# A change to a kernel

A Trainium2 kernel in Tile. Each change is traced through the code before it is run; then its result is given, and at the end why.

## The inputs

From the reference program:

~~~python
kernel_name = 'mk_xattn_ffn_d2_seqx_r4_85f874'
~~~

The reference program's inputs, by name, type and shape:

~~~text
x: float32 [8, 100, 512]
ctx_512: float32 [8, 361, 128]
L0_xattn_Wq: float32 [512, 512]
L0_xattn_Wkv_expand: float32 [1024, 128]
L0_xattn_Wout: float32 [512, 512]
L0_ffn_Wg: float32 [8, 512]
L0_ffn_W1: float32 [8, 352, 512]
L0_ffn_W2: float32 [8, 352, 512]
L0_ffn_W3: float32 [8, 512, 352]
L1_xattn_Wq: float32 [2048, 512]
L1_xattn_w_kc_q: float32 [16, 128, 384]
L1_xattn_w_kc_kv: float32 [16, 128, 128]
L1_xattn_W_qr: float32 [16, 384, 64]
L1_xattn_W_kr: float32 [16, 128, 64]
L1_xattn_Wo: float32 [512, 2048]
L1_ffn_w_gate_up: float32 [2816, 512]
L1_ffn_w_down: float32 [512, 1408]
~~~

## The kernel

This version passes the check below. Parts that the changes do not touch are left out, as marked.

~~~python
import math
from contextlib import ExitStack
import numpy as np
import concourse.bass as bass
import concourse.tile as tile
from concourse import mybir
from concourse.bass import ds, ts
from concourse.masks import make_identity
from concourse._compat import with_exitstack
F32 = mybir.dt.float32
BF16 = mybir.dt.bfloat16
I32 = mybir.dt.int32
AF = mybir.ActivationFunctionType
ALU = mybir.AluOpType
AX = mybir.AxisListType
P = 128
B, S, D = 8, 100, 512
N = B * S
L, DC = 361, 128
KC = D // P
NT = (N + P - 1) // P
ROWS = [min(P, N - t * P) for t in range(NT)]
HALF = N // 2
NH0, HD0 = 16, 32
NE, HE = 8, 352
CAP = 256
W = D + 4
NR = NT * P
HCH = [(0, 128), (128, 128), (256, 96)]
NH1, R1, CQ = 16, 64, 384
LC, LP = 3, 121
NI = 1408
OT, IT = 2 * NI // P, NI // P
LN_EPS = 1e-5
QMAX, QEPS = 127.0, 1e-8
RND = 1.5 * 2.0**23
NEG = -1e30
# ... lines 38 to 45 left out
):
    nc = tc.nc
    def open_pool(name, bufs=1, side="left"):
        guard = tc.tile_pool(name=name, bufs=bufs, side=side)
        pool = guard.__enter__()
        return pool, lambda: guard.__exit__(None, None, None)
    psum = ctx.enter_context(tc.tile_pool(name="psum", bufs=8, space=bass.MemoryType.PSUM))
    keep = ctx.enter_context(tc.tile_pool(name="keep", bufs=1))
    small = ctx.enter_context(tc.tile_pool(name="small", bufs=4))
    rows = ctx.enter_context(tc.tile_pool(name="rows", bufs=2))
    def bank(dtype=F32):
        cols = 512 if dtype == F32 else 1024
        return psum.tile([P, cols], dtype, tag="bank", name="bank")
    turn = [0]
    def evacuate(dst, src):
        turn[0] += 1
        if turn[0] % 2:
            nc.vector.tensor_copy(dst, src)
        else:
            nc.scalar.copy(dst, src)
    ident = keep.tile([P, P], F32, tag="ident", name="ident")
    make_identity(nc, ident)
    ident_bf = keep.tile([P, P], BF16, tag="ident_bf", name="ident_bf")
    nc.vector.tensor_copy(ident_bf, ident)
    ln_eps = keep.tile([P, 1], F32, tag="ln_eps", name="ln_eps")
    nc.vector.memset(ln_eps, LN_EPS)
    SB = NE * CAP // P
# ... lines 73 to 75 left out
    xs = [keep.tile([P, D], F32, tag=f"x{t}", name=f"x{t}") for t in range(NT)]
    def layernorm(t, xn=None):
        r = ROWS[t]
        stats = small.tile([P, 6], F32, tag="stats", name="stats")
        nc.vector.bn_stats(stats[:r], xs[t][:r])
        mv = small.tile([P, 2], F32, tag="mv", name="mv")
        nc.vector.bn_aggr(mv[:r], stats[:r])
        sd = small.tile([P, 1], F32, tag="sd", name="sd")
        nc.scalar.activation(sd[:r], mv[:r, 1:2], AF.Sqrt, bias=ln_eps[:r])
        rstd = small.tile([P, 1], F32, tag="rstd", name="rstd")
        nc.vector.reciprocal(rstd[:r], sd[:r])
        if xn is None:
            xn = rows.tile([P, D], F32, tag="xn", name="xn")
        nc.vector.tensor_scalar(
            xn[:r], xs[t][:r], mv[:r, 0:1], rstd[:r], ALU.subtract, ALU.mult
        )
        return xn
    def layernorm_transposed(xnT):
        for t, r in enumerate(ROWS):
            xn = layernorm(t)
            pt = bank().rearrange("p (c q) -> p c q", c=KC)
            for c in range(KC):
                nc.tensor.transpose(pt[:, c, :r], xn[:r, ts(c, P)], ident[:r, :r])
            evacuate(xnT[:, :, ds(t * P, r)], pt[:, :, :r])
    def quantise(v, q, scale, tmp, r, n):
        amax = small.tile([P, 1], F32, tag="amax", name="amax")
        nc.vector.tensor_reduce(amax[:r], v, AX.X, ALU.max, apply_absolute_value=True)
        nc.vector.tensor_scalar(scale, amax[:r], 1.0 / QMAX, QEPS, ALU.mult, ALU.max)
        inv = small.tile([P, 1], F32, tag="inv", name="inv")
        nc.vector.reciprocal(inv[:r], scale)
        nc.vector.tensor_scalar(tmp, v, inv[:r], RND, ALU.mult, ALU.add)
        nc.vector.tensor_scalar(q, tmp, RND, None, ALU.subtract)
    fold, close_fold = open_pool("fold", side="right")
    ate, close_ate = open_pool("attn0_early", side="right")
    at, close_at = open_pool("attn0")
    atw, close_atw = open_pool("attn0w", bufs=2)
    zeros = at.tile([P, D], F32, tag="zeros", name="zeros")
    nc.gpsimd.memset(zeros, 0.0)
    nobody = at.tile([P, SB, W - D], F32, tag="nobody", name="nobody")
    nc.gpsimd.memset(nobody, 0.0)
    nc.gpsimd.iota(
        nobody[:, :, 3].rearrange("p (e i) -> p e i", e=NE), pattern=[[0, NE], [P, CAP // P]],
        base=NR, channel_multiplier=1, allow_small_or_imprecise_dtypes=True,
    )
    ctx0 = ate.tile([P, B, S], F32, tag="ctx0", name="ctx0")
    wkv_sb = ate.tile([P, 2 * D], F32, tag="wkv", name="wkv_sb")
    wq_sb = ate.tile([P, KC, D], F32, tag="wq", name="wq_sb")
    xnT = ate.tile([P, KC, N], F32, tag="xnT", name="xnT0")
    wout_sb = at.tile([P, KC, D], F32, tag="wout", name="wout_sb")
    def load_x(t):
        nc.sync.dma_start(xs[t][: ROWS[t]], x[ds(t * P, ROWS[t]), :])
    load_x(0)
    nc.sync.dma_start(wkv_sb[:, :D], wkv0[:, :D])
    nc.sync.dma_start(ctx0[:, : B // 2], ctx_t[:, : B // 2, 0:S])
    load_x(1)
    nc.sync.dma_start(wq_sb, wq0.rearrange("(c p) o -> p c o", p=P))
    load_x(2)
    load_x(3)
    nc.sync.dma_start(wkv_sb[:, D:], wkv0[:, D:])
    nc.sync.dma_start(ctx0[:, B // 2 :], ctx_t[:, B // 2 :, 0:S])
    for t in range(4, NT):
        load_x(t)
    nc.sync.dma_start(wout_sb, wout0.rearrange("(c p) o -> p c o", p=P))
    slots_in = x_slot[1 : 1 + NE * CAP, :].rearrange("(n p) d -> p n d", p=P)
    nc.sync.dma_start(slots_in[:, :, :D], zeros.unsqueeze(1).to_broadcast([P, SB, D]))
# ... lines 141 to 145 left out
    mask = at.tile([S, 4, S], BF16, tag="mask", name="mask")
# ... lines 147 to 151 left out
    kT = at.tile([P, KC, N], F32, tag="kT", name="kT")
    oT = at.tile([P, KC, N], F32, tag="oT", name="oT")
    mv0 = at.tile([P, NT, 2], F32, tag="mv0", name="mv0")
    nc.gpsimd.memset(mv0, 1.0)
    sd0 = at.tile([P, NT], F32, tag="sd0", name="sd0")
    rstd0 = at.tile([P, NT], F32, tag="rstd0", name="rstd0")
    mvs = keep.tile([P, NT, 2], F32, tag="mvs", name="mvs")
# ... lines 159 to 163 left out
    def keys(h, o0=0, o1=KC):
        for o in range(o0, o1):
            pk = bank()
            nc.tensor.matmul(
                pk[:, :HALF], wkv_sb[:, ts(o, P)],
                ctx0[:, ds(h * 4, 4), :], start=True, stop=True,
            )
            nc.scalar.copy(kT[:, o, ts(h, HALF)], pk[:, :HALF])
    def token_stats(mvs, t0, t1):
        for t in range(t0, t1):
            r = ROWS[t]
            stats = small.tile([P, 6], F32, tag="stats", name="stats")
            nc.vector.bn_stats(stats[:r], xs[t][:r])
            nc.vector.bn_aggr(mvs[:r, t, :], stats[:r])
    def token_scales(mvs, sds, rstds, t0, t1):
        nc.scalar.activation(sds[:, t0:t1], mvs[:, t0:t1, 1], AF.Sqrt, bias=ln_eps)
        nc.vector.reciprocal(rstds[:, t0:t1], sds[:, t0:t1])
    def token_norm(t):
        r = ROWS[t]
        xn = ate.tile([P, D], F32, tag="xn0", name=f"xn0_{t}", bufs=NT)
        nc.vector.tensor_scalar(
            xn[:r], xs[t][:r], mv0[:r, t, 0:1], rstd0[:r, t : t + 1], ALU.subtract, ALU.mult
        )
        return xn
    def token_columns(t, xn):
        r = ROWS[t]
        pt = bank().rearrange("p (c q) -> p c q", c=KC)
        for c in range(KC):
            nc.tensor.transpose(pt[:, c, :r], xn[:r, ts(c, P)], ident[:r, :r])
        nc.scalar.copy(xnT[:, :, ds(t * P, r)], pt[:, :, :r])
    def queries0(b, n, parts=(0, 1)):
        per = 4 // n
        if parts[0] == 0:
            qT = atw.tile([P, KC, n * S], F32, tag=f"qT{n}", name=f"qT{b}")
# ... lines 198 to 213 left out
    def context_values(b):
        pv = bank()
        nc.tensor.matmul(pv[:S], ctx0[:, b, :], wkv_sb[:, D:], start=True, stop=True)
        v = atw.tile([S, D], F32, tag="v", name=f"v{b}", bufs=4)
        nc.scalar.copy(v, pv[:S])
        return v
    def attn0_scores(b, qT):
# ... lines 221 to 233 left out
        s = atw.tile([S, NH0, S], F32, tag="s", name=f"s{b}")
        mx = atw.tile([S, NH0], F32, tag="mx", name="mx")
        sm = atw.tile([S, NH0], F32, tag="sm", name="sm")
        return sc, s, mx, sm
    def less_max(sc, s, mx, j):
        rows4 = sc[j][:S, : 4 * S].rearrange("p (g k) -> p g k", g=4)
        nc.vector.tensor_reduce(mx[:, ts(j, 4)], rows4, AX.X, ALU.max)
        nc.vector.tensor_tensor(
            s[:, ts(j, 4), :], rows4,
            mx[:, ts(j, 4)].unsqueeze(2).to_broadcast([S, 4, S]), ALU.subtract,
        )
    def exponentials(s, half):
        nc.scalar.activation(s[:, ts(half, 8), :], s[:, ts(half, 8), :], AF.Exp)
    def shares(s, sm, half):
        part = s[:, ts(half, 8), :]
        nc.vector.tensor_reduce(sm[:, ts(half, 8)], part, AX.X, ALU.add)
        rs = atw.tile([S, 8], F32, tag="rs", name="rs")
        nc.vector.reciprocal(rs, sm[:, ts(half, 8)])
        nc.gpsimd.tensor_tensor(part, part, rs.unsqueeze(2).to_broadcast([S, 8, S]), ALU.mult)
    def weights_columns(s):
        pT = atw.tile([S, NH0, S], F32, tag="pT", name="pT")
        for j in range(4):
            pt = bank()
            for g in range(4):
                nc.tensor.transpose(pt[:S, ts(g, S)], s[:, 4 * j + g, :], ident[:S, :S])
            nc.scalar.copy(
                pT[:, ts(j, 4), :], pt[:S, : 4 * S].rearrange("p (g k) -> p g k", g=4)
            )
        return pT
    def attn0_values(b, v, pT):
        po = bank()
        for g in range(4):
            for j in range(4):
                nc.tensor.matmul(
                    po[ds(HD0 * j, HD0), ts(g, S)], v[:, ts(4 * g + j, HD0)],
                    pT[:, 4 * j + g, :], start=True, stop=True,
                )
        nc.scalar.copy(
            oT[:, :, ts(b, S)], po[:, : KC * S].rearrange("p (c q) -> p c q", c=KC)
        )
    QD = D // 4
    def project_part(t, po, lhs, rhs, chunks, c0, c1):
        r = ROWS[t]
        for c in range(c0, c1):
            if r == P:
                nc.tensor.matmul(
                    po[:, :D], lhs[:, c, ds(t * P, r)], rhs[:, c, :],
                    start=(c == 0), stop=(c == chunks - 1),
                )
                continue
            for j in range(4):
                nc.tensor.matmul(
                    po[ds(r * j, r), :QD], lhs[:, c, ds(t * P, r)], rhs[:, c, ts(j, QD)],
                    start=(c == 0), stop=(c == chunks - 1),
                )
    def project_add(t, po):
        r = ROWS[t]
        if r == P:
            nc.vector.tensor_tensor(xs[t], po[:, :D], xs[t], ALU.add)
            return
        for j in range(4):
            cols = xs[t][:r, ts(j, QD)]
            nc.vector.tensor_tensor(cols, po[ds(r * j, r), :QD], cols, ALU.add)
    def project_tile(t, lhs, rhs, chunks):
        po = bank()
        project_part(t, po, lhs, rhs, chunks, 0, chunks)
        project_add(t, po)
    queries_of, halves_of, soft, vals, xn0 = {}, {}, {}, {}, {}
    def first_norm(t0, t1):
        token_stats(mv0, t0, t1)
        token_scales(mv0, sd0, rstd0, t0, t1)
        for t in range(t0, t1):
            xn0[t] = token_norm(t)
    def take_values(*batches):
        for b in batches:
            vals[b] = context_values(b)
    def take_columns(*tiles):
        for t in tiles:
            token_columns(t, xn0.pop(t))
    def begin(b):
        soft[b] = attn0_scores(b, queries_of.pop(b))
        for j in range(2):
            less_max(*soft[b][:3], j)
    def first_half(b, between=lambda: None):
        _, s, mx, sm = soft[b]
        exponentials(s, 0)
        less_max(*soft[b][:3], 2)
        between()
        shares(s, sm, 0)
        less_max(*soft[b][:3], 3)
    def second_half(b, between=lambda: None):
        _, s, _, sm = soft[b]
        exponentials(s, 1)
        between()
        shares(s, sm, 1)
    def columns_of_weights(b):
        return weights_columns(soft.pop(b)[1])
    def finish_batch(b, pT):
        attn0_values(b, vals.pop(b), pT)
    for _ in range(2):
        nc.tensor.matmul(bank()[:, :384], zeros[:, :P], zeros[:, :384], start=True, stop=True)
# ... lines 335 to 355 left out
    for b in range(2, 6):
# ... lines 357 to 367 left out
        elif b == 5:
            queries0(6, 2, (1,))
            take_values(6, 7)
        else:
            take_columns(*{2: (4,), 4: (5, 6)}[b])
        if b < 4:
            project_tile(b - 2, oT, wout_sb, KC)
    close_ate()
    ew, close_ew = open_pool("ew", bufs=2, side="right")
    def load_expert(e):
        a = ew.tile([P, KC, HE], F32, tag="w1", name=f"w1_{e}")
        nc.sync.dma_start(a, w1[e].rearrange("(c p) h -> p c h", p=P))
        b = ew.tile([P, KC, HE], F32, tag="w2", name=f"w2_{e}")
        nc.sync.dma_start(b, w2[e].rearrange("(c p) h -> p c h", p=P))
        c = ew.tile([P, 3, D], F32, tag="w3", name=f"w3_{e}")
        for m, (m0, mr) in enumerate(HCH):
            nc.sync.dma_start(c[:mr, m, :], w3[e, ds(m0, mr), :])
        return a, b, c
    fw, close_fw = open_pool("fold_in", bufs=2, side="right")
    wqf = fold.tile([P, KC, NH1 * R1], F32, tag="wqf", name="wqf")
    gp, close_gp = open_pool("gate", side="right")
    GC = P // KC
    wg_sb = gp.tile([P, KC, GC], F32, tag="wg", name="wg_sb")
    nc.gpsimd.memset(wg_sb, 0.0)
    nc.sync.dma_start(wg_sb[:, :, :NE], wg.rearrange("(c p) e -> p c e", p=P))
    add_up = gp.tile([P, NE], F32, tag="add_up", name="add_up")
# ... lines 394 to 397 left out
    def gate_tile(tag, dtype=F32):
        return gp.tile([P, NT, NE], dtype, tag=tag, name=tag)
    def gate_col(tag, dtype=F32):
        return gp.tile([P, NT], dtype, tag=tag, name=tag)
# ... lines 402 to 406 left out
    before = gp.tile([P, P], BF16, tag="before", name="before")
# ... lines 408 to 412 left out
    ones_bf = gp.tile([P, P], BF16, tag="ones_bf", name="ones_bf")
    nc.gpsimd.memset(ones_bf, 1.0)
    spill = gp.tile([P, 2, NT], F32, tag="spill", name="spill")
# ... lines 416 to 419 left out
    x_all = gp.tile([P, NT, W], F32, tag="x_all", name="x_all")
# ... lines 421 to 440 left out
    def gate_norm(t):
        r = ROWS[t]
        nc.sync.dma_start(x_acc[ds(t * P, r), :], xs[t][:r])
        nc.vector.tensor_scalar(
            x_all[:r, t, :D], xs[t][:r], mvs[:r, t, 0:1], rstd_all[:r, t : t + 1],
            ALU.subtract, ALU.mult,
        )
    def gate_columns(t0, t1):
        xT = at.tile([P, KC, (t1 - t0) * P], F32, tag=f"gT{t0}", name=f"gT{t0}")
        for t in range(t0, t1):
            r = ROWS[t]
            pt = bank().rearrange("p (c q) -> p c q", c=KC)
            for c in range(KC):
                nc.tensor.transpose(pt[:, c, :r], x_all[:r, t, ts(c, P)], ident[:r, :r])
            dst = xT[:, :, ds((t - t0) * P, r)]
            if (t - t0) % 2:
                nc.vector.tensor_copy(dst, pt[:, :, :r])
            else:
                nc.scalar.copy(dst, pt[:, :, :r])
        return xT
    def gate_scores(t0, t1, xT):
        n = sum(ROWS[t0:t1])
        parts = at.tile([P, n], F32, tag=f"parts{t0}", name=f"parts{t0}")
# ... lines 464 to 484 left out
    def rank_choices(t0, t1):
# ... lines 486 to 489 left out
        def over_experts(a):
            return a[:, g].unsqueeze(2).to_broadcast([P, n, NE])
        s = score
        for k in range(2):
            m, top, hot = ms[k], tops[k], hots[k]
            nc.vector.tensor_reduce(m[:, g], s[:, g, :], AX.X, ALU.max)
            nc.vector.tensor_tensor(cand[:, g, :], s[:, g, :], over_experts(m), ALU.is_equal)
            nc.vector.tensor_tensor(cand[:, g, :], cand[:, g, :], rank[:, g, :], ALU.mult)
            nc.vector.tensor_reduce(top[:, g], cand[:, g, :], AX.X, ALU.max)
            nc.vector.tensor_tensor(hot[:, g, :], rank[:, g, :], over_experts(top), ALU.is_equal)
            if k == 1:
# ... lines 501 to 507 left out
        for r, c0, c1 in ((P, t0, full), (ROWS[-1], full, t1)):
            if c0 < c1:
                nc.vector.tensor_tensor(
                    both[:r, c0:c1, :], hots[0][:r, c0:c1, :], hots[1][:r, c0:c1, :], ALU.add
                )
        for t in range(max(t0, 1), t1):
            nc.vector.tensor_tensor(
                earlier[:, t, :], earlier[:, t - 1, :], both[:, t - 1, :], ALU.add
            )
        nc.vector.tensor_scalar(p1[:, g], p2[:, g], 1.0, None, ALU.add)
        nc.vector.reciprocal(p1[:, g], p1[:, g])
        nc.vector.tensor_tensor(p2[:, g], p2[:, g], p1[:, g], ALU.mult)
        nc.vector.tensor_tensor(x_all[:, g, D], p1[:, g], p2[:, g], ALU.subtract)
    def give_slots(t0, t1):
# ... lines 522 to 543 left out
        for t in range(t0, t1):
            r = ROWS[t]
            for k in range(2):
                d = nc.gpsimd.indirect_dma_start(
                    out=x_slot,
                    out_offset=bass.IndirectOffsetOnAxis(ap=to_i[k][:r, t : t + 1], axis=0),
                    in_=x_all[:r, t, :], in_offset=None,
                )
                tc.declare_no_dep(
# ... lines 553 to 555 left out
    def fold_load(i):
        wq_p = fw.tile([P, 2, D], F32, tag="wq_p", name=f"wq_p{i}")
        nc.sync.dma_start(wq_p, wq1[ds(2 * i * P, 2 * P), :].rearrange("(j p) d -> p j d", p=P))
        kq_p = fw.tile([P, 2, CQ // P, P], F32, tag="kq_p", name=f"kq_p{i}")
        qr_p = fw.tile([P, 2, CQ // P, R1], F32, tag="qr_p", name=f"qr_p{i}")
        for j in range(2):
            nc.sync.dma_start(kq_p[:, j], wkcq[2 * i + j].rearrange("(c p) k -> p c k", p=P))
            nc.sync.dma_start(qr_p[:, j], wqr[2 * i + j].rearrange("(c p) r -> p c r", p=P))
        return i, wq_p, kq_p, qr_p
    def fold_first(i, wq_p, kq_p, qr_p):
        pa = bank()
        for j in range(2):
            for c in range(CQ // P):
                nc.tensor.matmul(
                    pa[:, ts(j, R1)], kq_p[:, j, c, :], qr_p[:, j, c, :],
                    start=(c == 0), stop=(c == CQ // P - 1),
                )
        a_p = fw.tile([P, 2 * R1], F32, tag="a_p", name=f"a_p{i}")
        nc.scalar.copy(a_p, pa[:, : 2 * R1])
        return i, wq_p, a_p
    def fold_second(i, wq_p, a_p):
        pb = bank()
        for j in range(2):
            nc.tensor.matmul(
                pb[ds(R1 * j, R1), :], a_p[:, ts(j, R1)], wq_p[:, j, :], start=True, stop=True
            )
        f_p = fw.tile([P, D], F32, tag="f_p", name=f"f_p{i}")
        nc.scalar.copy(f_p, pb)
        return i, f_p
    def fold_third(i, f_p):
        pt = bank()
        for c in range(KC):
            nc.tensor.transpose(pt[:, ts(c, P)], f_p[:, ts(c, P)], ident)
        nc.scalar.copy(wqf[:, :, ts(i, P)], pt.rearrange("p (c r) -> p c r", c=KC))
    def fold_pair(i):
        fold_third(*fold_second(*fold_first(*fold_load(i))))
    pairs_left = list(range(2, NH1 // 2))
    loaded = [fold_load(0), fold_load(1)]
    begin(6)
    po = bank()
    project_part(2, po, oT, wout_sb, KC, 0, 2)
    pT = columns_of_weights(5)
    first_half(6)
    finish_batch(5, pT)
    second_half(6, lambda: token_stats(mvs, 0, 1))
    project_part(2, po, oT, wout_sb, KC, 2, KC)
    project_add(2, po)
    begin(7)
    po = bank()
    project_part(3, po, oT, wout_sb, KC, 0, 2)
    pT = columns_of_weights(6)
    first_half(7)
    finish_batch(6, pT)
    second_half(7, lambda: token_stats(mvs, 1, 2))
    nc.scalar.activation(sd0[:, 0:1], ln_eps, AF.Sqrt)
    project_part(3, po, oT, wout_sb, KC, 2, KC)
    project_add(3, po)
    token_stats(mvs, 2, 4)
    token_scales(mvs, sd_all, rstd_all, 0, 4)
# ... lines 615 to 626 left out
    gate_scores(0, 5, xT)
    po = bank()
    project_part(5, po, oT, wout_sb, KC, 0, KC)
    rank_choices(0, 5)
    give_slots(0, 5)
    part = fold_first(*loaded.pop(0))
    project_add(5, po)
    token_stats(mvs, 5, 6)
    token_scales(mvs, sd_all, rstd_all, 5, 7)
    nc.scalar.activation(sd0[:, 0:1], ln_eps, AF.Exp)
    for t in range(5, 7):
        gate_norm(t)
    part = fold_second(*part)
    xT = gate_columns(5, 7)
    fold_third(*part)
    gate_scores(5, 7, xT)
    part = fold_first(*loaded.pop(0))
    rank_choices(5, 7)
    give_slots(5, 7)
    part = fold_second(*part)
    pn = bank()
    for t in range(NT):
# ... lines 649 to 651 left out
    most = small.tile([P, 1], F32, tag="most", name="most")
    nc.vector.tensor_reduce(most, pn[:, :NE], AX.X, ALU.max)
    spilt = gp.tile([P, 1], I32, tag="spilt", name="spilt")
    nc.vector.tensor_scalar(spilt, most, float(CAP), None, ALU.is_gt)
    for n in range(2):
        loaded.append(fold_load(pairs_left.pop(0)))
    following = fold_first(*loaded.pop(0))
    fold_third(*part)
    fold_third(*fold_second(*following))
    close_atw()
    close_at()
    qw, close_qw = open_pool("qw")
    w1q = qw.tile([P, KC, 2 * NI], BF16, tag="w1q", name="w1q")
    w2q = qw.tile([P, IT, D], BF16, tag="w2q", name="w2q")
    sw = qw.tile([P, OT + KC], F32, tag="sw", name="sw")
    wkr_sb = qw.tile([P, NH1 // 2, DC], F32, tag="wkr", name="wkr_sb")
    cos_sb = qw.tile([LP, LC, DC], F32, tag="cos", name="cos_sb")
    sin_sb = qw.tile([LP, LC, DC], F32, tag="sin", name="sin_sb")
    nc.sync.dma_start(wkr_sb, wkr)
    nc.sync.dma_start(cos_sb, rope_cos)
    nc.sync.dma_start(sin_sb, rope_sin)
    def load_gate_up(n):
        w = qin.tile([P, D], F32, tag="gu", name=f"gu{n}", bufs=GB)
        nc.sync.dma_start(w, wgu[ts(n, P), :])
        return n, w
    def load_down(n):
        w = qin.tile([P, NI], F32, tag="dn", name=f"dn{n}", bufs=1)
        nc.sync.dma_start(w, wdn[ts(n, P), :])
        return n, w
    def quantise_gate_up(n, w):
        q = qin.tile([P, D], BF16, tag="gu_q", name=f"gu_q{n}", bufs=GB)
        quantise(w, q, sw[:, n : n + 1], w, P, D)
        return n, q
    def turn_gate_up(n, q):
        nc.sync.dma_start_transpose(w1q[:, :, ts(n, P)], q)
    def transpose_hidden(q, r, dst):
        for i0, cnt in ((0, 8), (8, IT - 8)):
            pt = bank(BF16).rearrange("p (c q) -> p c q", c=8)
            for i in range(cnt):
                nc.tensor.transpose(pt[:, i, :r], q[:r, ts(i0 + i, P)], ident_bf[:r, :r])
            evacuate(dst[:, ds(i0, cnt), :], pt[:, :cnt, :r])
    def quantise_down(n, w):
        q = qin.tile([P, NI], BF16, tag="dn_q", name=f"dn_q{n}", bufs=1)
        quantise(w, q, sw[:, OT + n : OT + n + 1], w, P, NI)
        return n, q
    def turn_down(n, q):
        nc.sync.dma_start_transpose(w2q[:, :, ts(n, P)], q)
    qin, close_qin = open_pool("weights_in")
    slot_rows, close_slot_rows = open_pool("slot_rows", bufs=2)
    gate_up_left = list(range(OT))
    HC = CAP // P
    GB = 3
    gate_up_in = [load_gate_up(gate_up_left.pop(0)) for _ in range(GB)]
    down_in = load_down(0)
    def quantise_next(turns):
        if gate_up_in:
            turns.append(quantise_gate_up(*gate_up_in.pop(0)))
            if gate_up_left:
                gate_up_in.append(load_gate_up(gate_up_left.pop(0)))
    turns = []
    for _ in range(GB):
        quantise_next(turns)
    in_order.__exit__(None, None, None)
    spills = nc.values_load(spilt[0:1, 0:1], min_val=0, max_val=1)
    with tc.If(spills > 0, preferred_fallthrough_block=False):
        sp, close_sp = open_pool("spill", side="right")
        wts = sp.tile([P, NT, NE], F32, tag="wts", name="wts")
        for k in range(2):
            nc.vector.scalar_tensor_tensor(
                probs[k], slot1[k], 0.0, probs[k], ALU.is_equal, ALU.mult
            )
            nc.vector.tensor_tensor(
                hots[k], hots[k], probs[k].unsqueeze(2).to_broadcast([P, NT, NE]), ALU.mult
            )
        nc.vector.tensor_tensor(wts, hots[0], hots[1], ALU.add)
        for t in range(NT):
            nc.vector.memset(xs[t], 0.0)
        for e in range(NE):
            c3 = sp.tile([P, 3, D], F32, tag="sp3", name=f"sp3_{e}")
            for m, (m0, mr) in enumerate(HCH):
                nc.sync.dma_start(c3[:mr, m, :], w3[e, ds(m0, mr), :])
            for t, r in enumerate(ROWS):
                pt = bank().rearrange("p (c q) -> p c q", c=KC)
                for c in range(KC):
                    nc.tensor.transpose(
                        pt[:, c, :r], x_all[:r, t, ts(c, P)], ident[:r, :r]
                    )
                xT = sp.tile([P, KC, P], F32, tag="spx", name=f"spx{e}_{t}")
                nc.scalar.copy(xT[:, :, :r], pt[:, :, :r])
                hT = sp.tile([P, 3, P], F32, tag="sph", name=f"sph{e}_{t}")
                for m, (m0, mr) in enumerate(HCH):
                    pw = bank()
                    for j, w in enumerate((w1, w2)):
                        a = sp.tile([P, KC, P], F32, tag=f"sp{j}", name=f"sp{j}_{e}_{t}_{m}")
# ... lines 746 to 753 left out
                    s = sp.tile([P, P], F32, tag="sps", name="sps")
# ... lines 755 to 766 left out
        row = sp.tile([P, NT], I32, tag="row", name="row")
        nc.gpsimd.iota(row, pattern=[[P, NT]], base=0, channel_multiplier=1)
        for t, r in enumerate(ROWS):
            nc.gpsimd.indirect_dma_start(
                out=x_acc, out_offset=bass.IndirectOffsetOnAxis(ap=row[:r, t : t + 1], axis=0),
                in_=xs[t][:r], in_offset=None, compute_op=ALU.add,
            )
        close_sp()
    close_gp()
    ff, close_ff = open_pool("ffn0")
    ffw, close_ffw = open_pool("ffn0w", bufs=2)
    def fetch(e):
        got = []
        for i in range(HC):
            xg = slot_rows.tile([P, W], F32, tag="row", name=f"xg{e}_{i}", bufs=4)
            d = nc.sync.dma_start(xg, x_slot[ds(1 + e * CAP + i * P, P), :])
            got.append((xg, d.ins))
        return got
    def choices(e, got):
        gates = []
        for i, (xg, _) in enumerate(got):
            one = ffw.tile([P, 1], F32, tag="one", name=f"one{e}_{i}", bufs=4)
            nc.vector.tensor_scalar(one, xg[:, D + 2 : D + 3], float(NE - e), None, ALU.is_equal)
            gate = ffw.tile([P, 1], F32, tag="gate", name=f"gate{e}_{i}", bufs=4)
            nc.vector.scalar_tensor_tensor(
                gate, xg[:, D : D + 1], one, xg[:, D + 1 : D + 2], ALU.mult, ALU.add
            )
            place = small.tile([P, 1], I32, tag="place", name=f"place{e}_{i}")
            nc.vector.tensor_copy(place, xg[:, D + 3 :])
            gates.append((gate, place))
        return gates
    def columns_of(e, got):
        xgT = ffw.tile([P, KC, CAP], F32, tag="xgT", name=f"xgT{e}")
        for i in range(HC):
            pt = bank().rearrange("p (c q) -> p c q", c=KC)
            for c in range(KC):
                nc.tensor.transpose(pt[:, c, :], got[i][0][:, ts(c, P)], ident)
            if i % 2:
                nc.vector.tensor_copy(xgT[:, :, ts(i, P)], pt)
            else:
                nc.scalar.copy(xgT[:, :, ts(i, P)], pt)
        return xgT
    wo_in = {}
    def load_wo(i0, n):
        for i in range(i0, i0 + n):
            m = i % 3
            if m < 2:
                w = ew.tile([P, KC, HE], F32, tag=f"w{m + 1}", name=f"wo{i}")
                w = w.rearrange("p c h -> p (c h)")
            else:
                w = ew.tile([P, 3, D], F32, tag="w3", name=f"wo{i}")
# ... lines 818 to 820 left out
                w[:, :, :D], wo1[ds(2 * i * P, 2 * P), :].rearrange("(j p) n -> p j n", p=P)
            )
            nc.sync.dma_start(w[:, :, D:], wkckv[2 * i : 2 * i + 2].rearrange("j p c -> p j c"))
            wo_in[i] = w
    slots = {0: fetch(0), 1: fetch(1)}
    behind_slots = tc.issue_after(slots[1][-1][1])
    behind_slots.__enter__()
    in_order = tc.manual_schedule(
        engines={mybir.EngineType.PE, mybir.EngineType.DVE, mybir.EngineType.Activation}
    )
    in_order.__enter__()
    turned = columns_of(0, slots[0])
    gates = choices(0, slots[0])
    for e in range(NE):
        w1_e, w2_e, w3_e = experts.pop(e)
        xgT = turned
        hT = ffw.tile([P, 3, CAP], F32, tag="hT", name=f"hT{e}")
        def gate_and_up(m):
            m0, mr = HCH[m]
            pw = bank()
            for j, w in enumerate((w1_e, w2_e)):
                for c in range(KC):
                    nc.tensor.matmul(
                        pw[:mr, ts(j, CAP)], w[:, c, ds(m0, mr)], xgT[:, c, :],
                        start=(c == 0), stop=(c == KC - 1),
                    )
            s = ffw.tile([P, CAP], F32, tag="silu", name="silu")
            nc.scalar.activation(s[:mr], pw[:mr, :CAP], AF.Silu)
            nc.vector.tensor_tensor(hT[:mr, m, :], s[:mr], pw[:mr, CAP:], ALU.mult)
        slots.pop(e)
        if e + 2 < NE:
            slots[e + 2] = fetch(e + 2)
        part, following = None, []
        gate_and_up(0)
        if loaded:
            part = fold_first(*loaded.pop(0))
            if pairs_left:
                loaded.append(fold_load(pairs_left.pop(0)))
        for t in turns:
            turn_gate_up(*t)
        quantise_next(following)
        quantise_next(following)
        if e:
            if wide:
                turn_down(*wide)
        gate_and_up(1)
        if part:
            part = fold_second(*part)
        wide = None
        if e < KC:
            wide = quantise_down(*down_in)
            if e + 1 < KC:
                down_in = load_down(e + 1)
        gate_and_up(2)
        quantise_next(following)
        turns = following
        if e + 2 < NE:
            experts[e + 2] = load_expert(e + 2)
        else:
            load_wo(3 * (e + 2 - NE), 3)
        if part:
            fold_third(*part)
        if e + 1 < NE:
            turned = columns_of(e + 1, slots[e + 1])
            gates_next = choices(e + 1, slots[e + 1])
        py = [bank() for _ in range(HC)]
        down = [(m, i) for m in range(len(HCH)) for i in range(HC)]
        if e == NE - 1:
            down.sort(key=lambda a: a[1])
        for m, i in down:
            mr = HCH[m][1]
            nc.tensor.matmul(
                py[i], hT[:mr, m, ts(i, P)], w3_e[:mr, m, :], start=(m == 0), stop=(m == 2)
            )
        for i in range(HC):
            gate, place = gates[i]
            y = rows.tile([P, D], F32, tag="xn", name=f"y{e}_{i}")
            if i % 2:
                nc.vector.tensor_scalar(y, py[i], gate, None, ALU.mult)
            else:
                nc.scalar.activation(y, py[i], AF.Copy, scale=gate)
            d = nc.gpsimd.indirect_dma_start(
                out=x_acc, out_offset=bass.IndirectOffsetOnAxis(ap=place[:, 0:1], axis=0),
                in_=y, in_offset=None, compute_op=ALU.add,
            )
            tc.declare_no_dep(
                d.ins, group=f"expert{e}", reason="a token has one slot at most of an expert"
            )
# ... lines 909 to 912 left out
    swT = ff.tile([OT + KC, P], F32, tag="swT", name="swT")
    nc.scalar.copy(swT, pt[: OT + KC, :P])
    nc.sync.dma_start(scale_row, swT)
    behind_slots.__exit__(None, None, None)
    close_ffw()
    close_ff()
    close_slot_rows()
    close_qin()
    for t, r in enumerate(ROWS):
        nc.sync.dma_start(xs[t][:r], x_acc[ds(t * P, r), :])
    vo, close_vo = open_pool("wvo")
    wvo = vo.tile([P, NH1, D], F32, tag="wvo", name="wvo")
    def value_weights(i):
        w = wo_in.pop(i)
        for j in range(2):
            pw = bank()
            nc.tensor.matmul(pw[:, :D], w[:, j, D:], w[:, j, :D], start=True, stop=True)
            if j or i > 5:
                nc.scalar.copy(wvo[:, 2 * i + j, :], pw[:, :D])
            else:
                nc.vector.tensor_copy(wvo[:, 2 * i + j, :], pw[:, :D])
        if i + 6 < NH1 // 2:
            load_wo(i + 6, 1)
    nc.scalar.activation(most, ln_eps, AF.Sqrt)
# ... lines 937 to 939 left out
    value_weights(6)
    normed.append(layernorm(1))
    value_weights(7)
    close_fw()
    close_ew()
    a1, close_a1 = open_pool("attn1")
    kvp, close_kvp = open_pool("context", bufs=2)
    xp, close_xp = open_pool("attn1_x", bufs=2, side="right")
    ctxT = a1.tile([P, NH1, N], F32, tag="ctxT", name="ctxT")
    qr = ctxT[:, NH1 // 2 :, :]
    def context_rows(b):
        kv = kvp.tile([LP, LC, DC], F32, tag="kv", name=f"kv{b}", bufs=1)
        for c in range(LC):
            nc.sync.dma_start(kv[:, c, :], ctx_n[b, ds(c * (LP - 1), LP), :])
        rot = kvp.tile([LP, LC, DC], F32, tag="rot", name=f"rot{b}", bufs=1)
        half = DC // 2
        kvr = kvp.tile([LP, LC, DC], F32, tag="kvr", name=f"kvr{b}")
# ... lines 957 to 966 left out
    def context_columns(b, kvr):
        pt = bank()[:, : LC * LP].rearrange("p (c l) -> p c l", c=LC)
        for c in range(LC):
            nc.tensor.transpose(pt[:, c, :], kvr[:, c, :], ident[:LP, :LP])
        kvT = kvp.tile([P, L], F32, tag="kvT", name=f"kvT{b}")
        nc.scalar.copy(kvT[:, :LP], pt[:, 0, :])
        nc.vector.tensor_copy(
            kvT[:, LP:].rearrange("p (c l) -> p c l", c=LC - 1), pt[:, 1:, 1:]
        )
        return kvT
    def token_rows(t):
        r = ROWS[t]
        xn = normed.pop(0) if normed else layernorm(t)
        pt = bank().rearrange("p (c q) -> p c q", c=KC)
        for c in range(KC):
            nc.tensor.transpose(pt[:, c, :r], xn[:r, ts(c, P)], ident[:r, :r])
        xT = xp.tile([P, KC, P], F32, tag="xT", name=f"xT2_{t}")
        nc.scalar.copy(xT[:, :, :r], pt[:, :, :r])
        return xT
    xT_next = token_rows(0)
    for t, r in enumerate(ROWS):
        xT = xT_next
        for p0 in range(0, NH1 // 2, 4):
            pq = bank().rearrange("p (i q) -> p i q", i=4)
            for i in range(4):
# ... lines 992 to 998 left out
            evacuate(qr[:, ds(p0, 4), ds(t * P, r)], pq[:, :, :r])
    in_order.__exit__(None, None, None)
    kvr, steps = context_rows(0)
    for step in steps:
# ... lines 1003 to 1005 left out
    close_fold()
    a1w, close_a1w = open_pool("attn1w", bufs=2)
    HP = NH1 // 2
    BROWS = NH1 * S
    BTILES = [(k, min(P, BROWS - k)) for k in range(0, BROWS, P)]
    VC = 4 * S
    def queries(b):
        qe = a1w.tile([P, 2, HP * S], F32, tag="qe", name=f"qe{b}")
# ... lines 1014 to 1024 left out
    def scores(qe, kvT, k0, r, odd):
        ps = bank()
        nc.tensor.matmul(ps[:r, :L], qe[:, ds(k0, r)], kvT, start=True, stop=True)
        nm = small.tile([P, 1], F32, tag="nm", name="nm")
        nc.vector.tensor_reduce(nm[:r], ps[:r, :L], AX.X, ALU.max, negate=True)
        e = a1w.tile([P, L], F32, tag="e", name="e", bufs=4)
        sm = small.tile([P, 1], F32, tag="sm1", name="sm1")
        nc.scalar.activation(e[:r], ps[:r, :L], AF.Exp, bias=nm[:r], accum_out=sm[:r])
        rs = small.tile([P, 1], F32, tag="rs1", name="rs1")
        nc.vector.reciprocal(rs[:r], sm[:r])
        (nc.vector if odd else nc.gpsimd).tensor_scalar_mul(e[:r], e[:r], rs[:r])
        return e
    def weights_transposed(e, pT, k0, r):
        pt = bank()[:, : LC * P].rearrange("p (c q) -> p c q", c=LC)
        for c in range(LC):
            nc.tensor.transpose(pt[:LP, c, :r], e[:r, ds(c * (LP - 1), LP)], ident[:r, :r])
        evacuate(pT[:, :, ds(k0, r)], pt[:LP, :, :r])
    def values(b, j, kvr, pT):
        pc = bank()
        for c in range(LC):
            nc.tensor.matmul(
                pc[:, :VC], kvr[:, c, :], pT[:, c, ts(j, VC)], start=(c == 0), stop=(c == LC - 1)
            )
        evacuate(
            ctxT.rearrange("p (i a) q -> p i a q", a=2)[:, ts(j % 2, 4), j // 2, ts(b, S)],
            pc[:, :VC].rearrange("p (i q) -> p i q", i=4),
        )
    late, ready = [], []
    def drain(n):
        while len(late) > n:
            late.pop(0)()
    def behind(b, i, e, kvr, pT):
        k0, r = BTILES[i]
        weights_transposed(e, pT, k0, r)
        while ready:
            values(*ready.pop(0))
        for j in range(NH1 // 4):
            if k0 < (j + 1) * VC <= k0 + r:
                ready.append((b, j, kvr, pT))
    qe = queries(0)
    for b in range(B):
        more = b + 1 < B
        pT = a1w.tile([LP, LC, BROWS], F32, tag="pT", name=f"pT{b}")
        if more:
            kvr_next, steps = context_rows(b + 1)
        for i, (k0, r) in enumerate(BTILES):
            e = scores(qe, kvT, k0, r, i % 2)
            if more and i % 2 and steps:
                steps.pop(0)()
            late.append(lambda a=(b, i, e, kvr, pT): behind(*a))
            drain(3)
            if more and i == (8 if b else 2):
                qe_next = queries(b + 1)
            if more and i == 10:
                kvT_next = context_columns(b + 1, kvr_next)
        if more:
            qe, kvr, kvT = qe_next, kvr_next, kvT_next
    drain(0)
    values(*ready.pop(0))
    close_a1w()
    close_kvp()
    f2, close_f2 = open_pool("ffn1")
    f2w, close_f2w = open_pool("ffn1w", bufs=2)
    swb = f2.tile([P, (OT + KC) * P], F32, tag="swb", name="swb")
    nc.sync.dma_start(
        swb, scale_row.rearrange("n p -> (n p)").unsqueeze(0).to_broadcast([P, (OT + KC) * P])
    )
    def quantised_rows(t):
        r = ROWS[t]
        xn = layernorm(t)
        q = f2w.tile([P, D], BF16, tag="xq", name="xq")
        sx = small.tile([P, 1], F32, tag="sx", name="sx")
        quantise(xn[:r], q[:r], sx[:r], xn[:r], r, D)
        return sx, q
    def columns_of_rows(t, xq):
        r = ROWS[t]
        pt = bank(BF16).rearrange("p (c q) -> p c q", c=8)
        for c in range(KC):
            nc.tensor.transpose(pt[:, c, :r], xq[:r, ts(c, P)], ident_bf[:r, :r])
        xqT = f2w.tile([P, KC, P], BF16, tag="xqT", name="xqT")
        nc.scalar.copy(xqT[:, :, :r], pt[:, :KC, :r])
        return xqT
    def hidden(t, sx, xqT):
        r = ROWS[t]
        hid = f2w.tile([P, NI], F32, tag="hid", name="hid")
        for c0 in range(0, NI, 512):
            n = min(512, NI - c0)
            pg, pu = bank(), bank()
            for pw, off in ((pg, c0), (pu, NI + c0)):
                for c in range(KC):
                    nc.tensor.matmul(
                        pw[:r, :n], xqT[:, c, :r], w1q[:, c, ds(off, n)],
                        start=(c == 0), stop=(c == KC - 1),
                    )
            g = f2w.tile([P, 512], F32, tag="g", name="g")
            nc.vector.scalar_tensor_tensor(
                g[:r, :n], pg[:r, :n], sx[:r], swb[:r, ds(c0, n)], ALU.mult, ALU.mult
            )
            nc.scalar.activation(g[:r, :n], g[:r, :n], AF.Silu)
            u = f2w.tile([P, 512], F32, tag="u", name="u")
            nc.vector.scalar_tensor_tensor(
                u[:r, :n], pu[:r, :n], sx[:r], swb[:r, ds(NI + c0, n)], ALU.mult, ALU.mult
            )
            nc.gpsimd.tensor_tensor(hid[:r, ds(c0, n)], g[:r, :n], u[:r, :n], ALU.mult)
        q = f2w.tile([P, NI], BF16, tag="hq", name="hq")
        sh = small.tile([P, 1], F32, tag="sh", name="sh")
        quantise(hid[:r], q[:r], sh[:r], hid[:r], r, NI)
        return q, sh
    def columns_of_hidden(t, q):
        r = ROWS[t]
        hqT = f2w.tile([P, IT, P], BF16, tag="hqT", name="hqT", bufs=4)
        transpose_hidden(q, r, hqT[:, :, :r])
        return hqT
    def down(t, hqT, sh):
        r = ROWS[t]
        pd = bank()
        for i in range(IT):
            nc.tensor.matmul(
                pd[:r, :D], hqT[:, i, :r], w2q[:, i, :], start=(i == 0), stop=(i == IT - 1)
            )
        y = f2w.tile([P, D], F32, tag="y", name="y")
        nc.vector.scalar_tensor_tensor(
            y[:r], pd[:r, :D], sh[:r], swb[:r, OT * P :], ALU.mult, ALU.mult
        )
        nc.vector.tensor_tensor(y[:r], y[:r], xs[t][:r], ALU.add)
        nc.sync.dma_start(out[ds(t * P, r), :], y[:r])
    rows_q, hidden_q, hidden_T = {}, {}, []
    def finish(kept):
        while len(hidden_T) > kept:
            down(*hidden_T.pop(0))
    order = [NT - 1, *range(NT - 1)]
    for k in range(NT + 2):
        last = order[k - 1] if 1 <= k <= NT else None
        if k < NT:
            po = bank()
            lead = NH1 if k == 1 else 5
            project_part(order[k], po, ctxT, wvo, NH1, 0, lead)
        if k >= 2:
            t = order[k - 2]
            q, sh = hidden_q.pop(t)
            hidden_T.append((t, columns_of_hidden(t, q), sh))
        if k == NT:
            finish(2)
        if last is not None:
            sx, xq = rows_q.pop(last)
            xqT = columns_of_rows(last, xq)
            if k < NT:
                project_part(order[k], po, ctxT, wvo, NH1, lead, max(lead, 9))
            hidden_q[last] = hidden(last, sx, xqT)
        if k < NT:
            project_part(order[k], po, ctxT, wvo, NH1, lead if k == 0 else max(lead, 9), NH1)
            project_add(order[k], po)
            rows_q[order[k]] = quantised_rows(order[k])
        finish(3 if k < NT else 0)
    close_f2w()
    close_f2()
    close_a1()
    close_vo()
    close_qw()
def _rope_tables():
    f = np.float32
    inv_freq = (f(1.0) / f(10000.0) ** (np.arange(0, DC, 2, dtype=f) / f(DC))).astype(f)
    freqs = np.arange(L, dtype=f)[:, None] * inv_freq[None, :]
    sin = np.repeat(np.sin(freqs), 2, axis=-1).astype(f)
    cos = np.repeat(np.cos(freqs), 2, axis=-1).astype(f)
    sin[:, : DC // 2] *= -1
    tables = []
    for a in (cos, sin):
        chunks = np.stack([a[c * (LP - 1) : c * (LP - 1) + LP] for c in range(LC)], axis=1)
        chunks[0, 1:] = 0
        tables.append(np.ascontiguousarray(chunks))
    return tables
def kernel(**inputs):
    import concourse.bacc as bacc
    from concourse.bass_utils import run_bass_kernel_spmd
    a = {k: np.asarray(v) for k, v in inputs.items()}
    cos, sin = _rope_tables()
    ordered = [
        ("x", a["x"].reshape(N, D)),
        ("ctx_n", a["ctx_512"]),
        ("ctx_t", a["ctx_512"].transpose(2, 0, 1)),
        ("rope_cos", cos),
        ("rope_sin", sin),
        ("wq0", a["L0_xattn_Wq"].T),
        ("wkv0", a["L0_xattn_Wkv_expand"].T),
        ("wout0", a["L0_xattn_Wout"].T),
# ... lines 1211 to 1216 left out
        ("wqr", a["L1_xattn_W_qr"]),
        ("wkr", a["L1_xattn_W_kr"].reshape(NH1 // 2, 2, DC, R1).transpose(1, 3, 0, 2).reshape(P, NH1 // 2, DC)),
        ("wkckv", a["L1_xattn_w_kc_kv"]),
        ("wo1", a["L1_xattn_Wo"].T),
# ... lines 1221 to 1225 left out
    for name, v in ordered:
        v = np.ascontiguousarray(v)
        arrays[f"in_{name}"] = v
        args.append(
            nc.dram_tensor(f"in_{name}", v.shape, mybir.dt.from_np(v.dtype), kind="ExternalInput").ap()
        )
    out = nc.dram_tensor("out_y", (N, D), F32, kind="ExternalOutput").ap()
# ... lines 1233 to 1237 left out
~~~

## The check

Each version is built for the chip and then run in the instruction-level simulator with its race detector on. The run must end, and the outputs must be finite and agree with the reference within bounds. A version can fail by a data race, a semaphore race, a deadlock, NaN or inf, wrong values, a read of memory that it has not written, or a refusal by the build. The simulator fills memory that was never written with NaN and refuses most reads of bytes that still belong to an earlier tile. Tile gives a tile its slot at its first write; tiles of one tag take their slots in the order in which the code first writes them, while other ready work may be reordered; a deadlock over slots is found when the kernel is built.

## Change 1, to the kernel above

~~~diff
--- before.py
+++ after.py
@@ -105,6 +105,8 @@
         nc.vector.reciprocal(inv[:r], scale)
         nc.vector.tensor_scalar(tmp, v, inv[:r], RND, ALU.mult, ALU.add)
         nc.vector.tensor_scalar(q, tmp, RND, None, ALU.subtract)
+    def turn_by_dma(dst, q):
+        nc.sync.dma_start_transpose(dst, q)
     fold, close_fold = open_pool("fold", side="right")
     ate, close_ate = open_pool("attn0_early", side="right")
     at, close_at = open_pool("attn0")
@@ -683,7 +685,7 @@
         quantise(w, q, sw[:, n : n + 1], w, P, D)
         return n, q
     def turn_gate_up(n, q):
-        nc.sync.dma_start_transpose(w1q[:, :, ts(n, P)], q)
+        turn_by_dma(w1q[:, :, ts(n, P)], q)
     def transpose_hidden(q, r, dst):
         for i0, cnt in ((0, 8), (8, IT - 8)):
             pt = bank(BF16).rearrange("p (c q) -> p c q", c=8)
@@ -695,7 +697,7 @@
         quantise(w, q, sw[:, OT + n : OT + n + 1], w, P, NI)
         return n, q
     def turn_down(n, q):
-        nc.sync.dma_start_transpose(w2q[:, :, ts(n, P)], q)
+        turn_by_dma(w2q[:, :, ts(n, P)], q)
     qin, close_qin = open_pool("weights_in")
     slot_rows, close_slot_rows = open_pool("slot_rows", bufs=2)
     gate_up_left = list(range(OT))
@@ -703,14 +705,13 @@
     GB = 3
     gate_up_in = [load_gate_up(gate_up_left.pop(0)) for _ in range(GB)]
     down_in = load_down(0)
-    def quantise_next(turns):
+    def quantise_next():
         if gate_up_in:
-            turns.append(quantise_gate_up(*gate_up_in.pop(0)))
+            turn_gate_up(*quantise_gate_up(*gate_up_in.pop(0)))
             if gate_up_left:
                 gate_up_in.append(load_gate_up(gate_up_left.pop(0)))
-    turns = []
     for _ in range(GB):
-        quantise_next(turns)
+        quantise_next()
     in_order.__exit__(None, None, None)
     spills = nc.values_load(spilt[0:1, 0:1], min_val=0, max_val=1)
     with tc.If(spills > 0, preferred_fallthrough_block=False):
@@ -850,30 +851,23 @@
         slots.pop(e)
         if e + 2 < NE:
             slots[e + 2] = fetch(e + 2)
-        part, following = None, []
+        part = None
         gate_and_up(0)
         if loaded:
             part = fold_first(*loaded.pop(0))
             if pairs_left:
                 loaded.append(fold_load(pairs_left.pop(0)))
-        for t in turns:
-            turn_gate_up(*t)
-        quantise_next(following)
-        quantise_next(following)
-        if e:
-            if wide:
-                turn_down(*wide)
+        quantise_next()
+        quantise_next()
         gate_and_up(1)
         if part:
             part = fold_second(*part)
-        wide = None
         if e < KC:
-            wide = quantise_down(*down_in)
+            turn_down(*quantise_down(*down_in))
             if e + 1 < KC:
                 down_in = load_down(e + 1)
         gate_and_up(2)
-        quantise_next(following)
-        turns = following
+        quantise_next()
         if e + 2 < NE:
             experts[e + 2] = load_expert(e + 2)
         else:
@@ -1098,10 +1092,13 @@
         return sx, q
     def columns_of_rows(t, xq):
         r = ROWS[t]
+        xqT = f2w.tile([P, KC, P], BF16, tag="xqT", name="xqT")
+        if t != order[-1]:
+            turn_by_dma(xqT[:, :, :r], xq[:r])
+            return xqT
         pt = bank(BF16).rearrange("p (c q) -> p c q", c=8)
         for c in range(KC):
             nc.tensor.transpose(pt[:, c, :r], xq[:r, ts(c, P)], ident_bf[:r, :r])
-        xqT = f2w.tile([P, KC, P], BF16, tag="xqT", name="xqT")
         nc.scalar.copy(xqT[:, :, :r], pt[:, :KC, :r])
         return xqT
     def hidden(t, sx, xqT):
@@ -1132,8 +1129,11 @@
         return q, sh
     def columns_of_hidden(t, q):
         r = ROWS[t]
-        hqT = f2w.tile([P, IT, P], BF16, tag="hqT", name="hqT", bufs=4)
-        transpose_hidden(q, r, hqT[:, :, :r])
+        hqT = f2w.tile([P, IT, P], BF16, tag="hqT", name="hqT", bufs=6)
+        if t != order[-1]:
+            turn_by_dma(hqT[:, :, :r], q[:r])
+        else:
+            transpose_hidden(q, r, hqT[:, :, :r])
         return hqT
     def down(t, hqT, sh):
         r = ROWS[t]
@@ -1155,27 +1155,31 @@
     order = [NT - 1, *range(NT - 1)]
     for k in range(NT + 2):
         last = order[k - 1] if 1 <= k <= NT else None
-        if k < NT:
-            po = bank()
-            lead = NH1 if k == 1 else 5
-            project_part(order[k], po, ctxT, wvo, NH1, 0, lead)
+        lead = NH1 if k == 1 else 11
+        if last is not None:
+            sx, xq = rows_q.pop(last)
+            if last != order[-1]:
+                xqT = columns_of_rows(last, xq)
         if k >= 2:
             t = order[k - 2]
             q, sh = hidden_q.pop(t)
-            hidden_T.append((t, columns_of_hidden(t, q), sh))
+            if t != order[-1]:
+                hidden_T.append((t, columns_of_hidden(t, q), sh))
+        if k < NT:
+            po = bank()
+            project_part(order[k], po, ctxT, wvo, NH1, 0, lead)
         if k == NT:
             finish(2)
+            xqT = columns_of_rows(last, xq)
         if last is not None:
-            sx, xq = rows_q.pop(last)
-            xqT = columns_of_rows(last, xq)
-            if k < NT:
-                project_part(order[k], po, ctxT, wvo, NH1, lead, max(lead, 9))
             hidden_q[last] = hidden(last, sx, xqT)
         if k < NT:
-            project_part(order[k], po, ctxT, wvo, NH1, lead if k == 0 else max(lead, 9), NH1)
+            project_part(order[k], po, ctxT, wvo, NH1, lead, NH1)
             project_add(order[k], po)
             rows_q[order[k]] = quantised_rows(order[k])
-        finish(3 if k < NT else 0)
+        if k == NT + 1:
+            hidden_T.append((order[-1], columns_of_hidden(order[-1], q), sh))
+        finish(4 if k < NT else 0)
     close_f2w()
     close_f2()
     close_a1()
~~~

### Trace

1. The diff, in order.
 - New helper `turn_by_dma`: an SP transposing DMA. `turn_gate_up` and `turn_down` call it (`w1q`, `w2q`).
 - `quantise_next` turns at once; the lists `turns` and `following` go.
 - Expert loop: the turns move up beside their quantisation, and `wide` goes.
 - `columns_of_rows`: DMA into `xqT` except for `order[-1]`.
 - `columns_of_hidden`: `hqT` goes from 4 to 6 bufs, with DMA except for `order[-1]`.
 - Last loop: `lead` 11, transposes moved to the front, the last tile handled apart, `finish(3)` becomes `finish(4)`.

2. Early turns. Three weights are turned before the loop and three per expert. After e=5, 3+18=21 are done, and e=6 does the 22nd. `OT` = 2·1408/128 = 22, so every column block of `w1q` is filled. `turn_down` runs for e=0..3, which is `KC` blocks of `w2q`. `dn_q` has one buffer. The write of e+1 waits for the transpose of e, which now precedes it in the code. Each DMA depends on an earlier quantisation. Lines 909 to 912 are left out; the printed lines after the loop use neither `turns` nor `wide`. Nothing fails here.

3. Are the new DMA operands legal? Tile 6 has 800−768 = 32 rows and the others have 128, both multiples of 16. The dtype is BF16, and the destination is SBUF with 256-byte steps in `xqT` and `hqT`. The Trainium skill asks for HWDGE, a 2-byte dtype, a partition count that is a multiple of 16 and 32-byte alignment. Its warning about two transposing streams concerns different streams, and all of these issue from SP. The operands are legal.

4. Space. `hqT` is 11·128·2 = 2816 bytes per buffer, so growth is 5632. The new `ffn1w` is 2·(1024+1024+5632+2048+2048+2816+2048) + 6·2816 = 33280+16896 = 50176. With `swb` 13312, the two final pools take 63488. In the attention phase they replace `attn1w` (12800 for `qe`, 5888 for `e`, 38400 for `pT`, so 57088) and `context` (1536+1536+3072+2944 = 9088), 66176 in all. The pools beneath are the same (`keep`, `small`, `rows`, `qw`, `wvo`, `attn1`). The new phase is therefore below a peak that already fits.

5. Last loop, values. `order` = [6,0,1,2,3,4,5].
 - k=0: parts 0..11, then 11..16 of tile 6.
 - k=1: `lead` 16 completes tile 0 at once; the tail range is empty.
 - k=4: last=2, tile 1 is appended, tile 3 is projected.
 - k=7: last=5, `xq` is popped, tile 4 is appended, `finish(2)`, then the PE path for tile 5 and `hidden(5)`.
 - k=8: `q, sh` of tile 5 are popped and appended by the final `if`, then `finish(0)`.
 Every tile gets one `down`, and `order` is bound before any call. The data flow is complete.

6. Slots of `hqT`. The list holds 4 at the end of k=5 and 5 inside k=6, before `finish(4)` runs `down(6)`. Six buffers cover that.

7. Slots of `sh`. The line is `sh = small.tile([P, 1], F32, tag="sh", name="sh")`, and `small` has `bufs=4`, which the change leaves alone. Its first write is the scale line in `quantise`; its last reader is the `scalar_tensor_tensor` in `down`. `hidden` runs on tiles 6,0,1,2 at k=1..4, filling four slots. At k=5 `hidden(3)` writes a fifth `sh`, which needs the slot of tile 6, so `down(6)` must have run. Where is `down(6)` now? At the end of k=5 `hidden_T` is [6,0,1,2], length 4, and `finish(4)` releases nothing. At k=6 tile 3 makes it 5, and `down(6)` comes at the end of k=6, after `hidden(4)`.

8. Can `down(6)` be pulled ahead of the fifth `sh`? `in_order` was left before the last loop, so ready work may move. In the old code the fifth `sh` also preceded `down(6)` in the text, at k=5. There `pd` of `down(6)` followed only the banks of `hidden(3)`, whose matmuls need no fifth `sh`. Hoisting worked, which explains the passing version. The new position must be tested separately.

9. In the new code `pd = bank()` of `down(6)` is first written after the `pg, pu` banks of `hidden(4)`, since both carry the tag `bank`. First writes within a tag keep code order. Those banks are written by matmuls reading `xqT` of tile 4, filled by `turn_by_dma(xqT[:, :, :r], xq[:r])` at the start of k=6. That `xq` comes from `quantised_rows(4)` at the end of k=5.

10. Does `quantised_rows(4)` get through? It calls `quantise`, which writes `inv = small.tile([P, 1], F32, tag="inv", name="inv")`. The same tag serves the call inside `hidden(3)`, which stands earlier in k=5. There `nc.vector.reciprocal(inv[:r], scale)` reads `scale`, the fifth `sh`. So the `inv` of `hidden(3)` cannot be written before that `sh` gets a slot, and the `inv` of tile 4's rows cannot be first written before it. The spare slots of `inv` do not help, because the order within the tag binds.

11. The circle: fifth `sh` → release by `down(6)` → its `pd` → banks of `hidden(4)` → `xqT(4)` → `xq(4)` → `inv` of rows 4 → `inv` of `hidden(3)` → fifth `sh`. Each arrow is a data dependency, a slot release or the order of a tag. No reordering on the engines breaks it, and `hqT` at six buffers does not touch it.

12. Remaining places. `xqT` and `hq` keep two buffers. The `hq` of tile 4 takes the slot of tile 2, whose transpose precedes it at k=5. `project_part` still sets `start` only at c=0. No other fault was found.

13. Weighing. The early turns, operand shapes, space and final tile all close. The one certain fault is the extra iteration by which `down(6)` is postponed while `sh` still has four slots. The cycle comes from the unrolled code and should be found while the build assigns slots, so a deadlock is forecast before any values are computed.

Verdict before the run: it deadlocks (chance of passing: 4 in 100).

### Result

The version deadlocked.

~~~text
DeadlockException: Deadlock detected!
Tile sh_9337 (needed by I-9340, InstTensorScalarPtr from kernel.py::103) is waiting for a slot of tag 'sh' (without tag= or offset=, a tile's tag is its name) of pool 'small' (bufs=4); all of that tag's slots are held by sh_8946, sh_9040, sh_9139, sh_9238.
If the tiles on a line above must be live at the same time, raise bufs= for their tag or give some of them another tag.
  line 1237, in kernel: with tile.TileContext(nc) as tc:
~~~

## Trying a fix

Step 7 found it: the waiting `sh_9337` is the fifth `sh`, of tile 3. The holders `sh_8946`, `sh_9040`, `sh_9139` and `sh_9238` belong to tiles 6, 0, 1 and 2 in `small` (bufs=4). Six slots are needed, because `hidden(4)` precedes `down(6)`; `ffn1w` has room.

~~~diff
--- before.py
+++ after.py
@@ -1125,5 +1125,5 @@
             nc.gpsimd.tensor_tensor(hid[:r, ds(c0, n)], g[:r, :n], u[:r, :n], ALU.mult)
         q = f2w.tile([P, NI], BF16, tag="hq", name="hq")
-        sh = small.tile([P, 1], F32, tag="sh", name="sh")
+        sh = f2w.tile([P, 1], F32, tag="sh", name="sh", bufs=6)
         quantise(hid[:r], q[:r], sh[:r], hid[:r], r, NI)
         return q, sh
~~~

At k=6 the list holds tiles 6, 0, 1, 2 and 3, and `hidden(4)` adds a sixth `sh`; six slots cover this without hoisting `down(6)`. At k=7 `finish(2)` comes before `hidden(5)`. The pool `ffn1w` grows by six padded slots of 32 bytes, 192 in all, against 2688 spare in step 4, while `small` shrinks. The new transposes have not yet been simulated, a modest remaining risk. Chance of passing: 87 in 100.

The patched version passed the check.

The run confirms that six slots for `sh` end the deadlock, and that the moved transposes and the final tile give right values in the simulator; it was not run on a chip. The patch cures the fault for the check and gives up only a little space in `ffn1w`. "Six slots are needed" holds for the written order; whether five pass was not run. `bufs=6` on the tile in `small` is another place, which was not run.

## Why change 1 failed

The deciding rule is the stated slot rule: a tile takes its slot at its first write, and tiles of one tag are first written in code order. Before the change the fifth `sh` also preceded `down(6)` in the text, but none of the banks ahead of the `pd` of `down(6)` needed the fifth `sh`, so `down(6)` could be reached. The longer circle of step 11 is likely, since the message does not print its links.

On a chip. The build stops while the instructions are being ordered, so no program exists and nothing reaches a chip.

The trace in hindsight. The forecast was right. Step 7 counted the four slots of `sh` against `down(6)`. That count alone does not decide, since the passing kernel also writes the fifth `sh` before `down(6)` in the text; steps 9 to 11 add why the postponed `down(6)` can no longer be moved ahead. The result confirms the tag, the pool and the four holders, but prints only the blocked `sh`, so the links of steps 9 to 11 through `bank` and `inv` remain likely. Step 8's "Hoisting worked" is an inference from the kernel passing, not a printed fact. Its "followed only the banks of `hidden(3)`" is too narrow: in the old k=5 the `po` of tile 4 and the transposes' banks also come before `pd`, though none of them needs the fifth `sh`. Recounted: 22 gate-up turns, 2816 bytes for each `hqT`, 50176 for `ffn1w`, list length 4 at the end of k=5 and 5 inside k=6. Step 2 set lines 909 to 912 aside without resting on them. Step 12 named no second fault, and the patched version passed without showing one.

To carry over. When a software pipeline keeps one more iteration pending, count the slots of every tile carried to the delayed consumer, small scale columns included, and not only the large buffer whose `bufs` was raised. Then follow whether the delayed consumer can still be reached through the other tags' write order.
